# A change to a kernel

A Trainium2 kernel in raw Bass for eight cores. Each change is traced through the code before it is run; then its result is given, and at the end why.

## The inputs

The reference program's inputs, by name, type and shape, before any split over the cores:

~~~text
L0_attn_x: float32 [16, 2048, 1024]
L0_attn_Wk: float32 [1024, 1024]
L0_attn_Wq: float32 [1024, 1024]
L0_attn_Wv: float32 [1024, 1024]
L0_attn_Wo: float32 [1024, 1024]
L0_attn_bo: float32 [1024]
L0_ffn_w1: float32 [4096, 1024]
L0_ffn_conv_w: float32 [4096, 1, 3]
L0_ffn_conv_b: float32 [4096]
L0_ffn_w2: float32 [1024, 4096]
~~~

## The kernel

This version passes the check below. Parts that the changes do not touch are left out, as marked.

~~~python
import numpy as np
import ml_dtypes
import concourse.bass as bass
import concourse.mybir as mybir
from concourse.bass_utils import run_bass_kernel_spmd
F32 = mybir.dt.float32
BF16 = mybir.dt.bfloat16
I16 = mybir.dt.int16
FP8 = mybir.dt.float8e4
ALU = mybir.AluOpType
AF = mybir.ActivationFunctionType
AX = mybir.AxisListType
C_RND = 1.5 * 2.0 ** 23
N_CORES = 8
NSEQ = 2
L = 2048
NB = L // 128
TT = 512
NT = L // TT
NTB = TT // 128
NG = NSEQ * NT
D = 1024
KC = 8
NPAIR = 8
M = 64
GRP = L // M
DH = 4096
NHC = 32
ITERS = 6
EPS_LN = 1e-5
NPC = 16
LAG = 3
BF = ml_dtypes.bfloat16
MAX_GROUPS = ((0, 8), (8, 16), (16, 24), (24, 30), (30, 32))
MAX_AFTER = {g[1] - 1: i for i, g in enumerate(MAX_GROUPS)}
A_FROM, A_TO = 2, 25
def a_slots(hc):
    n = A_TO - A_FROM
    lo, hi = hc - A_FROM, hc - A_FROM + 1
    if hc < A_FROM or hc >= A_TO:
        return range(0)
    return range(lo * NHC // n, hi * NHC // n)
class Own:
    def __init__(self, eng, sem):
        self.eng = eng
        self.sem = sem
        self.n = 0
    def inc(self, ins):
        ins.then_inc(self.sem, 1)
        self.n += 1
        return self.n
    def wait(self, n=None):
        self.eng.wait_ge(self.sem, self.n if n is None else n)
class Kernel:
    def __init__(self):
# ... lines 56 to 63 left out
            def _(sp):
                self.sp_program(sp)
            @block.tensor
            def _(pe):
                self.pe_program(pe)
            @block.vector
            def _(ve):
                self.dve_program(ve)
            @block.scalar
            def _(ac):
                self.act_program(ac)
            @block.gpsimd
            def _(gp):
                self.gp_program(gp)
    def dram(self, name, shape, dt, kind="Internal"):
        return self.nc.dram_tensor(name, list(shape), dt, kind=kind).ap()
    def inp(self, name, shape, dt):
        return self.dram(name, shape, dt, kind="ExternalInput")
    def host_const(self, name, arr, dt):
        self.hosts[name] = arr
        return self.inp(name, arr.shape, dt)
# ... lines 85 to 103 left out
        self.xq_sp = self.dram("xq_sp", [NG, 128, KC, TT], BF16)
# ... lines 105 to 108 left out
    def on_chip(self):
        nc = self.nc
        def sb(name, f, dt):
            return nc.alloc_sbuf_tensor(name, [128, f], dt).ap()
        hx = self.hx = sb("hx", 16384, F32)
        ag = self.ag = sb("ag", 8192, F32)
        wr = self.wr = sb("wr", 16384, F32)
        rs = self.rs = sb("rs", 10760, F32)
        self.pb = [nc.alloc_psum_tensor("pb%d" % i, [128, 512], F32).ap()
# ... lines 118 to 124 left out
        self.cw2 = sb("cw2_sb", 3 * NHC, F32)
        self.cb = sb("cb_sb", NHC, F32)
# ... lines 127 to 134 left out
        def c(i, n=1):
            return cell[:, i:i + n]
# ... lines 137 to 159 left out
        self.sc2 = [c(184, 4), c(188, 4)]
        self.xnT = hx[:, 0:8192].bitcast(BF16)
        self.v = hx[:, 8192:16384].bitcast(BF16)
        self.a1 = ag[:, 0:4096].bitcast(BF16)
        self.a3 = ag[:, 4096:8192].bitcast(BF16)
# ... lines 165 to 190 left out
        self.pP = rs[:, 5120:5632]
        self.u = rs[:, 5632:6144]
        self.y = rs[:, 6144:6656]
        self.blk = rs[:, 6656:6784]
        self.p3 = rs[:, 6912:7936].bitcast(BF16)
        self.p3t = rs[:, 7936:8960].bitcast(BF16)
        self.w1f = wr[:, 0:8192].bitcast(FP8)
        self.w2f = wr[:, 8192:16384].bitcast(FP8)
        self.h2q = ag.bitcast(BF16)
        self.hb = [rs[:, 0:514], rs[:, 516:1030]]
        self.accA = [rs[:, 1032:1544], rs[:, 1544:2056]]
        self.accB = rs[:, 2056:2568]
        self.macc = rs[:, 2568:3080]
        self.qa = [rs[:, 3080 + i * 256:3336 + i * 256].bitcast(I16)
                   for i in (0, 1)]
        self.xa = [rs[:, 3592 + i * 512:4104 + i * 512] for i in range(4)]
        self.invbc = [rs[:, 5640 + i * 512:6152 + i * 512] for i in (0, 1)]
        self.xq = [rs[:, 6664 + i * 2048:8712 + i * 2048].bitcast(BF16)
                   for i in (0, 1)]
    def h2s(self, i):
        return self.hx[:, i * 512:(i + 1) * 512]
    def semaphores(self):
        names = """own_dve own_gp bar const ones blk bo
        w_v w_q w_k w_kt w_qt w_o inv_st inv_ld
        x_ld0 x_ld1 x_ld2 ln_mv ln_rstd ln_xn ln_z ln_rd ln_q ln_tx ln_tq ln_ex
        ln_eq ln_seam xl xq_st v_ps v_ev0 v_ev1
        xlb ql_ps kl_ps qbd kbd kl_ev s2_ps s2_nm s2_exp x2_ev xt_ps xt_ev c_ps
        w0_ps w0_ev u_ev0 w2_ps w2_ev w2_dv w34_ps w_nx p_nx u_ps u_ev
        a3_ps a3_ev0 a3_ev1 a1_ps a1_ev0 a1_ev1
        l3_ps l3_mx l3_nm p3_exp p3_tp p3_cp o_ps o_ev zt_ps zt_ev g_ps g_ev0
        g_ev1
        l_ps l_nm l_exp l_sm l_tp l_cp a_ps xb_ld0 xb_ld1 xb_bo xa_add xa_st0
        xa_st1
        wa_ld0 wa_ld1 wa_abs tot_ps wsc wt_ld0 wt_ld1 wt_dv wt_st0 wt_st1
        w1_ld w2_ld xq_ld0 xq_ld1 iv_ld0 iv_ld1 h_ps sm_ps h_ev h_edge h_a1 h_a3
        h_si mx m_tp m_dg m_bc q_ti q_cv ya yb ev_a ev_b r_ld0 r_ld1 r_ld2 r_ld3
        o_st0 o_st1 o_st2 o_st3""".split()
        self.S = {n: self.nc.alloc_semaphore(name=n) for n in names}
    def barrier(self, eng, who):
        self.n_bar[who] = self.n_bar.get(who, 0) + 1
        eng.drain().then_inc(self.S["bar"], 1)
        eng.wait_ge(self.S["bar"], 5 * self.n_bar[who])
    def sp_program(self, sp):
        S = self.S
        for dst, src in ((self.idb, self.idb_d), (self.idf, self.idf_d),
                         (self.eye, self.eye_d), (self.cw, self.cw_d),
                         (self.cb, self.cb_d)):
            sp.dma_start(out=dst, in_=src).then_inc(S["const"], 16)
        for b in range(NB + LAG):
            self.sp_ln(sp, 0, b)
# ... lines 241 to 246 left out
        sp.dma_start(out=self.blk, in_=self.blk_d).then_inc(S["blk"], 16)
# ... lines 248 to 266 left out
        sp.dma_start(out=self.blk, in_=self.blk_d).then_inc(S["blk"], 16)
# ... lines 268 to 274 left out
        for i in range(4):
            sp.dma_start(out=self.w1f.bitcast(BF16)[:, i * 4096:(i + 1) * 4096],
                         in_=self.w1_sp[:, i * 4096:(i + 1) * 4096]
                         ).then_inc(S["w1_ld"], 16)
        self.sp_xb_load(sp, 1, 0)
        for i in range(NB + 1):
# ... lines 281 to 288 left out
        for i in range(4):
            sp.dma_start(out=self.w2f.bitcast(BF16)[:, i * 4096:(i + 1) * 4096],
                         in_=self.w2_sp[:, i * 4096:(i + 1) * 4096]
                         ).then_inc(S["w2_ld"], 16)
        self.sp_xa_wait(sp, 1)
        sp.wait_ge(S["inv_st"], 32)
        self.barrier(sp, "sp")
        self.sp_ffn(sp)
    def sp_ln(self, sp, s, b):
        S = self.S
        if b < NB:
            g = s * NB + b
            if g >= 3:
                sp.wait_ge(S["ln_q"], g - 2)
            sp.dma_start(out=self.xt[g % 3],
                         in_=self.x_d[s, b * 128:b * 128 + 128, :]
                         ).then_inc(S["x_ld%d" % (g % 3)], 16)
    def sp_xq_store(self, sp, s, b):
        S = self.S
        if b >= 4 and b % 2 == 0 and (b - 4) // 2 < NB // 2:
            j = (b - 4) // 2
            t, half = divmod(j, 2)
            sp.wait_ge(S["ln_eq"], s * NB + 2 * j + 2)
            sp.dma_start(
                out=self.xq_sp[s * NT + t][:, :, half * 256:half * 256 + 256],
                in_=self.xqst.rearrange("p (kc c) -> p kc c", kc=KC)
            ).then_inc(S["xq_st"], 16)
    def sp_inv(self, sp, s):
        sp.wait_ge(self.S["ln_rd"], NB * (s + 1))
        sp.dma_start(out=self.inv_sp[s].rearrange("b p -> p b"),
                     in_=self.invsx[:, s * NB:(s + 1) * NB],
                     allow_slow_non_contiguous=True).then_inc(self.S["inv_st"], 16)
    def sp_abs_load(self, sp, k):
        S = self.S
        if k >= 2:
            sp.wait_ge(S["wa_abs"], k - 1)
        sp.dma_start(out=self.stg[k % 2], in_=self.weight_piece(k)
                     ).then_inc(S["wa_ld%d" % (k % 2)], 16)
    def weight_piece(self, k):
        if k < NPC:
            kc, half = divmod(k, 2)
            return self.w1_d[kc * 128:(kc + 1) * 128,
                             half * 2048:half * 2048 + 2048]
        k -= NPC
        return self.w2_d[k * 256:k * 256 + 256, :].rearrange(
            "(j p) c -> p j c", p=128)
    def sp_tern_load(self, sp, k):
        S = self.S
        if k >= 2:
            sp.wait_ge(S["wt_st%d" % (k % 2)], 16 * (k // 2))
        else:
            sp.wait_ge(S["wa_abs"], 2 * NPC - 1 + k)
        sp.dma_start(out=self.stg[k % 2], in_=self.weight_piece(k)
                     ).then_inc(S["wt_ld%d" % (k % 2)], 16)
    def sp_tern_store(self, sp, k):
        S = self.S
        dst = self.w1_sp if k < NPC else self.w2_sp
        sp.wait_ge(S["wt_dv"], 2 * (k + 1))
        sp.dma_start(out=dst[:, (k % NPC) * 1024:(k % NPC) * 1024 + 1024
                             ].rearrange("p (h c) -> p h c", h=2),
                     in_=self.stg[k % 2].bitcast(BF16).rearrange(
                         "p (h c) -> p h c", h=2)[:, :, 0:512]
                     ).then_inc(S["wt_st%d" % (k % 2)], 16)
    def sp_xb_load(self, sp, s, i):
        S = self.S
        if i < NB:
            g = s * NB + i
            if g >= 2:
                sp.wait_ge(S["xa_st%d" % (g % 2)], 16 * (g // 2))
            sp.dma_start(out=self.xb[g % 2],
                         in_=self.x_d[s, i * 128:i * 128 + 128, :]
                         ).then_inc(S["xb_ld%d" % (g % 2)], 16)
    def sp_xa_store(self, sp, s, i):
        S = self.S
        if 0 <= i < NB:
            g = s * NB + i
            sp.wait_ge(S["xa_add"], 2 * (g + 1))
            sp.dma_start(out=self.xa_sp[s, i * 128:i * 128 + 128, :],
                         in_=self.xb[g % 2]).then_inc(S["xa_st%d" % (g % 2)], 16)
    def sp_xa_wait(self, sp, s):
        for i in range(2):
            sp.wait_ge(self.S["xa_st%d" % i], 16 * (NB // 2) * (s + 1))
    def sp_xq(self, sp, gt):
        S = self.S
        s, t = divmod(gt, NT)
        if gt >= 2:
            sp.wait_ge(S["h_ps"], NHC * (gt - 1))
        sp.dma_start(out=self.xq[gt % 2].rearrange("p (kc c) -> p kc c", kc=KC),
                     in_=self.xq_sp[gt]).then_inc(S["xq_ld%d" % (gt % 2)], 16)
        if gt >= 2:
            sp.wait_ge(S["h_ev"], NHC * (gt - 1))
        sp.dma_start(
            out=self.invbc[gt % 2],
            in_=self.inv_sp[s, t * NTB:(t + 1) * NTB, :].rearrange(
                "(o b) p -> o (b p)", o=1).broadcast_to([128, TT])
        ).then_inc(S["iv_ld%d" % (gt % 2)], 16)
    def sp_ffn(self, sp):
        S = self.S
        self.sp_xq(sp, 0)
        for s in range(NSEQ):
            for o in (0, 1):
                flat = self.inv_sp[s].rearrange("b p -> (b p)")
                src = flat[512 - o:512 - o + 1025:512].rearrange("(o c) -> o c",
                                                                 o=1)
                sp.dma_start(out=self.invseam[:, s * 6 + o:s * 6 + o + 5:2],
                             in_=src.broadcast_to([128, 3]),
                             allow_slow_non_contiguous=True).then_inc(S["inv_ld"], 16)
        for gt in range(1, NG + 1):
            t = gt - 1
            if gt < NG:
                self.sp_xq(sp, gt)
            if t:
                self.sp_out(sp, t - 1, 1)
            self.sp_res(sp, t, 0)
            self.sp_out(sp, t, 0)
            self.sp_res(sp, t, 1)
        self.sp_out(sp, NG - 1, 1)
        for i in range(4):
            sp.wait_ge(S["o_st%d" % i], 16 * 2 * NG)
    def sp_res(self, sp, gt, half):
        S = self.S
        s, t = divmod(gt, NT)
        for tb in range(NTB):
            n = 2 * gt + half
            if n:
                sp.wait_ge(S["o_st%d" % tb], 16 * n)
            tok = t * TT + tb * 128
            sp.dma_start(out=self.xa[tb],
                         in_=self.xa_sp[s, tok:tok + 128,
                                        half * 512:half * 512 + 512]
                         ).then_inc(S["r_ld%d" % tb], 16)
    def sp_out(self, sp, gt, half):
        S = self.S
        s, t = divmod(gt, NT)
        for tb in range(NTB):
            sp.wait_ge(S["ev_b" if half else "ev_a"], gt * NTB + tb + 1)
            tok = t * TT + tb * 128
            sp.dma_start(out=self.out_d[s, tok:tok + 128,
                                        half * 512:half * 512 + 512],
                         in_=self.xa[tb]).then_inc(S["o_st%d" % tb], 16)
    def pe_program(self, pe):
        S = self.S
# ... lines 431 to 445 left out
    def pe_ln(self, pe, s, b):
        S = self.S
        g = s * NB + b
        pe.wait_ge(S["ln_z"], g + 1)
        if g:
            pe.wait_ge(S["ln_ex"], g)
        for kc in range(KC):
            ins = pe.transpose(self.pbf[5][:, kc * 128:(kc + 1) * 128],
                               self.z2[g % 2][:, kc * 128:(kc + 1) * 128],
# ... lines 455 to 459 left out
        for kc in range(KC):
# ... lines 461 to 464 left out
    def pe_v(self, pe, s, b, half):
        S = self.S
# ... lines 467 to 474 left out
        for kc in range(KC):
# ... lines 476 to 481 left out
    def pe_landmarks(self, pe, s):
        S = self.S
        pb = self.pb
        if s:
            pe.matmul(pb[3][:, 0:2 * NPC], self.ones, self.absacc, start=True,
                      stop=True).then_inc(S["tot_ps"], 1)
        pe.wait_ge(S["xlb"], s + 1)
        for name, slot, bank, sem in (("w_q", 0, 0, "ql_ps"),
# ... lines 490 to 532 left out
        pe.matmul(pb[0], self.blk, self.x2, start=True, stop=True
                  ).then_inc(S["c_ps"], 1)
        pe.wait_ge(S["xt_ev"], s + 1)
        pe.matmul(pb[1], self.blk, self.xT2, start=True, stop=True
                  ).then_inc(S["c_ps"], 1)
# ... lines 538 to 545 left out
    def pe_hop(self, pe, s, it, hop):
        S = self.S
        pb = self.pb
# ... lines 549 to 584 left out
    def pe_third_tp(self, pe, s, pr, q):
        S = self.S
# ... lines 587 to 598 left out
    def pe_third_o(self, pe, s, pr):
        S = self.S
        g = s * NPAIR + pr
        pe.wait_ge(S["p3_cp"], 4 * (g + 1))
        for tb in range(NB):
            ins = pe.matmul(self.pb[7][:, 256:384],
                            self.p3t[:, tb * 128:tb * 128 + 128],
                            self.v[:, tb * D + pr * 128:tb * D + pr * 128 + 128],
                            start=(tb == 0), stop=(tb == NB - 1))
        ins.then_inc(S["o_ps"], 1)
    def pe_third(self, pe, s):
        S = self.S
        pb = self.pb
# ... lines 612 to 668 left out
        for pr in range(NPAIR):
            for h in range(2):
                if pr >= 1:
                    pe.wait_ge(S["g_ev%d" % h], s * NPAIR + pr)
                pe.matmul(pb[5 + h], self.ztbd[:, pr * 128:(pr + 1) * 128],
                          self.slot[0][:, pr * D + h * 512:
                                       pr * D + h * 512 + 512],
                          start=True, stop=True).then_inc(S["g_ps"], 1)
    def pe_first(self, pe, s):
        S = self.S
        pb = self.pb
        for i in range(NB + LAG):
            if i < NB:
                g = s * NB + i
                for h in range(2):
                    if g:
                        pe.wait_ge(S["l_exp"], 2 * (g - 1) + h + 1)
                    for kc in range(KC):
                        ins = pe.matmul(
                            pb[h],
                            self.xnT[:, kc * L + i * 128:kc * L + i * 128 + 128],
                            self.a1[:, kc * D + h * 512:kc * D + h * 512 + 512],
                            start=(kc == 0), stop=(kc == KC - 1))
                    ins.then_inc(S["l_ps"], 1)
            if s == 0 and 2 <= i < NB + 2:
                self.pe_ln(pe, 1, i - 2)
            if s == 0 and i >= LAG:
                self.pe_v(pe, 1, i - LAG, 0)
            if 1 <= i <= NB:
                g = s * NB + i - 1
                pe.wait_ge(S["l_sm"], g + 1)
                if g:
                    pe.wait_ge(S["l_cp"], g)
                for j in range(KC):
                    ins = pe.transpose(self.pbf[2][:, j * 128:(j + 1) * 128],
                                       self.p1[g % 2][:, j * 128:(j + 1) * 128],
                                       self.idb)
                ins.then_inc(S["l_tp"], 1)
            if s == 0 and i >= LAG:
                self.pe_v(pe, 1, i - LAG, 1)
            if 1 <= i <= NB:
# ... lines 710 to 715 left out
                            pb[3 + h], self.s1t[g % 2][:, pr * 128:(pr + 1) * 128],
                            self.g[:, pr * D + h * 512:pr * D + h * 512 + 512],
                            start=(pr == 0), stop=(pr == NPAIR - 1))
                    ins.then_inc(S["a_ps"], 1)
    def pe_ffn(self, pe):
        S = self.S
        pb = self.pb
        pe.wait_ge(S["w1_ld"], 64)
        for gt in range(NG):
            pe.wait_ge(S["xq_ld%d" % (gt % 2)], 16 * (gt // 2 + 1))
            for hc in range(NHC):
                g = gt * NHC + hc
                if g >= 3:
                    pe.wait_ge(S["h_ev"], g - 2)
                for kc in range(KC):
                    ins = pe.matmul(pb[4 + g % 3],
                                    self.w1f[:, kc * DH + hc * 128:
                                             kc * DH + hc * 128 + 128],
                                    self.xq[gt % 2][:, kc * TT:(kc + 1) * TT],
                                    start=(kc == 0), stop=(kc == KC - 1))
                ins.then_inc(S["h_ps"], 1)
                if gt == 0:
                    if hc >= 4:
                        pe.wait_ge(S["h_edge"], hc - 3)
                    for kc in range(KC):
                        ins = pe.matmul(pb[hc % 4][:, 0:12],
                                        self.w1f[:, kc * DH + hc * 128:
                                                 kc * DH + hc * 128 + 128],
                                        self.xqseam[:, kc * 12:kc * 12 + 12],
                                        start=(kc == 0), stop=(kc == KC - 1))
                    ins.then_inc(S["sm_ps"], 1)
                else:
                    for k in a_slots(hc):
                        self.pe_second(pe, gt - 1, 0, k)
            for k in range(NHC):
                if gt:
                    self.pe_second(pe, gt - 1, 1, k)
                if k == 7:
                    pe.wait_ge(S["mx"], gt + 1)
                    for j in range(NTB):
                        ins = pe.transpose(pb[7][:, j * 128:(j + 1) * 128],
                                           self.macc[:, j * 128:(j + 1) * 128],
                                           self.idf)
                    ins.then_inc(S["m_tp"], 1)
                if k == 11:
                    pe.wait_ge(S["m_dg"], gt + 1)
                    pe.matmul(pb[7], self.ones, self.macc, start=True, stop=True
                              ).then_inc(S["m_bc"], 1)
        for half in range(2):
            for k in range(NHC):
                self.pe_second(pe, NG - 1, half, k)
    def pe_second(self, pe, gt, half, hc):
        S = self.S
        if half == 0:
            pe.wait_ge(S["q_cv"], gt * NHC + hc + 1)
            if gt == 0 and hc == 0:
                pe.wait_ge(S["w2_ld"], 64)
                pe.wait_ge(S["h_edge"], NHC)
        for tb in range(NTB):
            if hc == 0 and half:
                pe.wait_ge(S["ev_a"], gt * NTB + tb + 1)
            elif hc == 0 and gt:
                pe.wait_ge(S["ev_b"], (gt - 1) * NTB + tb + 1)
            ins = pe.matmul(self.pb[tb],
                            self.h2q[:, hc * TT + tb * 128:
                                     hc * TT + tb * 128 + 128],
                            self.w2f[:, hc * D + half * 512:
                                     hc * D + half * 512 + 512],
                            start=(hc == 0), stop=(hc == NHC - 1))
        ins.then_inc(S["yb" if half else "ya"], 1)
    def dve_program(self, ve):
        S = self.S
        own = self.dv = Own(ve, S["own_dve"])
        ve.memset(self.crnd_neg, -C_RND)
        ve.memset(self.neghalf, -0.5)
# ... lines 791 to 805 left out
    def dve_ln(self, ve, s, b):
        S, own = self.S, self.dv
# ... lines 808 to 840 left out
        if b >= LAG:
# ... lines 842 to 847 left out
            dst = self.xl.rearrange("p (kc n) -> p kc n", kc=KC)[
                :, :, bb * 4:bb * 4 + 4]
            ve.reduce_sum(dst, src, axis=AX.X).then_inc(S["xl"], 1)
    def dve_v(self, ve, s, b):
        S = self.S
        g = s * NB + b
        ve.wait_ge(S["v_ps"], 2 * g + 2)
        ve.tensor_copy(self.v[:, b * D + 512:b * D + 1024], self.pb[7]
                       ).then_inc(S["v_ev1"], 1)
    def bd(self, dst, h):
        return dst[64 * h:64 * h + 64, :].rearrange(
            "p (pr c) -> p pr c", pr=NPAIR)[:, :, 64 * h:64 * h + 64]
    def v3(self, a):
        return a.rearrange("p (pr m) -> p pr m", pr=NPAIR)
    def dve_landmarks(self, ve, s):
        S, own = self.S, self.dv
        pb, v3 = self.pb, self.v3
# ... lines 865 to 894 left out
        own.inc(ve.reduce_max(self.s2m, v3(pb[2]), axis=AX.X))
# ... lines 896 to 912 left out
        own.inc(ve.reduce_max(self.cmx, v3(pb[0]), axis=AX.X))
        ve.wait_ge(S["c_ps"], 2 * s + 2)
        own.inc(ve.reduce_max(self.rmx, v3(pb[1]), axis=AX.X))
# ... lines 916 to 926 left out
    def dve_a3(self, ve, s, pr):
        S = self.S
        g = s * NPAIR + pr
        ve.wait_ge(S["a3_ps"], 2 * g + 1)
        ve.tensor_copy(self.a3[:, pr * D:pr * D + 512], self.pb[4 + 2 * (pr % 2)]
                       ).then_inc(S["a3_ev0"], 1)
    def w_of(self, i):
        return self.ww.rearrange("p (pr c) -> p pr c", pr=NPAIR)[
            :, :, i * M:(i + 1) * M]
    def w34(self, h, i):
        return self.pb[5 + h].rearrange("p (pr c) -> p pr c", pr=4)[
            :, :, i * M:(i + 1) * M]
    def dve_hop(self, ve, s, it, part):
        S, own = self.S, self.dv
# ... lines 941 to 972 left out
                def q(a):
                    return a[:, hs].rearrange("p (pr m) -> p pr m", pr=4)
# ... lines 975 to 993 left out
    def dve_abs(self, ve, k):
        S = self.S
        ve.wait_ge(S["wa_ld%d" % (k % 2)], 16 * (k // 2 + 1))
        ve.reduce_sum(self.absacc[:, k:k + 1], self.stg[k % 2], axis=AX.X,
                      apply_absolute_value=True).then_inc(S["wa_abs"], 1)
    def dve_tern(self, ve, k):
        S = self.S
# ... lines 1001 to 1011 left out
    def dve_prep(self, ve, s, k):
        if s == 0:
            self.dve_abs(ve, k)
        else:
            self.dve_tern(ve, k)
    def dve_third_cp(self, ve, s, pr, q):
        S = self.S
        g = s * NPAIR + pr
        ve.wait_ge(S["p3_tp"], 4 * g + q + 1)
        if g:
            ve.wait_ge(S["o_ps"], g)
        ve.tensor_copy(self.p3t[:, q * 512:q * 512 + 512], self.pbf[7][:, 0:512]
                       ).then_inc(S["p3_cp"], 1)
    def dve_third_o(self, ve, s, pr):
        S, own = self.S, self.dv
# ... lines 1027 to 1040 left out
        S, own = self.S, self.dv
# ... lines 1042 to 1081 left out
    def a1_of(self, pr, h):
        return self.a1.rearrange("p (kc c) -> p kc c", kc=KC)[
            :, 4 * h:4 * h + 4, pr * 128:(pr + 1) * 128]
    def dve_first(self, ve, s):
        S, own = self.S, self.dv
        pb = self.pb
        for i in range(NB + LAG):
            if i < NB:
                g = s * NB + i
                for h in range(2):
                    ve.wait_ge(S["l_ps"], 2 * g + h + 1)
                    own.inc(ve.reduce_max(self.rm1[h], pb[h], axis=AX.X))
                    own.wait()
                    if g:
# ... lines 1096 to 1100 left out
            if i < NB:
                p1 = self.p1[g % 2].rearrange("p (h m) -> p h m", m=M)
                ve.wait_ge(S["l_exp"], 2 * g + 2)
                own.inc(ve.reduce_sum(self.ssum, p1, axis=AX.X))
                own.wait()
                own.inc(ve.reciprocal(self.srec, self.ssum))
# ... lines 1107 to 1110 left out
                self.dve_prep(ve, s, NPC + i)
            if s == 0 and i >= LAG:
                self.dve_v(ve, 1, i - LAG)
            if 1 <= i <= NB:
                g = s * NB + i - 1
                ve.wait_ge(S["xb_bo"], g + 1)
                for h in range(2):
                    ve.wait_ge(S["a_ps"], 2 * g + h + 1)
                    xb = self.xb[g % 2][:, h * 512:h * 512 + 512]
                    ve.tensor_tensor(xb, pb[3 + h], xb, ALU.add
                                     ).then_inc(S["xa_add"], 1)
    def dve_ffn(self, ve):
        S, own = self.S, self.dv
        pb = self.pb
        zero = self.seam.rearrange("p (hs c) -> p hs c", c=8)[:, :, 0:8:7]
        own.inc(ve.memset(zero, 0.0))
        own.wait()
        ve.wait_ge(S["inv_ld"], 64)
        for gt in range(NG):
            ve.wait_ge(S["iv_ld%d" % (gt % 2)], 16 * (gt // 2 + 1))
            self.dve_scale(ve, gt, 0)
            for hc in range(NHC):
                g = gt * NHC + hc
                h, a = self.hb[hc % 2], self.accA[hc % 2]
                if hc + 1 < NHC:
                    self.dve_scale(ve, gt, hc + 1)
                ve.wait_ge(S["h_edge"], g + 1)
                ve.wait_ge(S["h_a1"], g + 1)
                if g:
                    ve.wait_ge(S["h_a3"], g)
                own.inc(ve.scalar_tensor_tensor(
                    self.accB, h[:, 0:TT], self.cw2[:, 3 * hc:3 * hc + 1], a,
                    ALU.mult, ALU.add))
                own.wait()
                ve.scalar_tensor_tensor(
                    a, h[:, 2:TT + 2], self.cw2[:, 3 * hc + 2:3 * hc + 3],
                    self.accB, ALU.mult, ALU.add).then_inc(S["h_a3"], 1)
                if hc >= 2 and hc - 2 in MAX_AFTER:
                    self.dve_max(ve, gt, MAX_AFTER[hc - 2])
                if gt and hc == A_TO + 1:
                    self.dve_out(ve, gt - 1, 0)
            self.dve_max(ve, gt, len(MAX_GROUPS) - 1)
            self.dve_quant(ve, gt)
            if gt:
                self.dve_out(ve, gt - 1, 1)
        self.dve_out(ve, NG - 1, 0)
        self.dve_out(ve, NG - 1, 1)
    def dve_scale(self, ve, gt, hc):
        S, own = self.S, self.dv
        g = gt * NHC + hc
        s, t = divmod(gt, NT)
        h = self.hb[hc % 2]
        ve.wait_ge(S["h_ps"], g + 1)
        if g >= 2:
            ve.wait_ge(S["h_a1"], g - 1)
            ve.wait_ge(S["h_a3"], g - 1)
        ve.tensor_tensor(h[:, 1:TT + 1], self.pb[4 + g % 3],
                         self.invbc[gt % 2], ALU.mult).then_inc(S["h_ev"], 1)
        if gt == 0:
            ve.wait_ge(S["sm_ps"], hc + 1)
            own.inc(ve.tensor_tensor(
                self.seam[:, hc * 16:hc * 16 + 16].rearrange(
                    "p (s c) -> p s c", s=2)[:, :, 1:7],
                self.pb[hc % 4][:, 0:12].rearrange(
                    "p (s c) -> p s c", s=2), self.invseam.rearrange(
                    "p (s c) -> p s c", s=2), ALU.mult))
            own.wait()
        c = hc * 16 + s * 8 + 2 * t
        ve.tensor_copy(h[:, 0:TT + 2:TT + 1], self.seam[:, c:c + 2]
                       ).then_inc(S["h_edge"], 1)
    def dve_max(self, ve, gt, i):
        S, own = self.S, self.dv
        lo, hi = MAX_GROUPS[i]
        ve.wait_ge(S["h_si"], gt * NHC + hi)
        ve.wait_ge(S["h_a3"], gt * NHC + min(hi + 2, NHC))
        src = self.hx[:, lo * 512:hi * 512].rearrange("p (n c) -> p c n",
                                                      n=hi - lo)
        if i == 0:
            if gt:
                ve.wait_ge(S["m_bc"], gt)
            own.inc(ve.tensor_reduce(self.macc, src, AX.X, ALU.max,
                                     apply_absolute_value=True))
            own.wait()
            return
        own.inc(ve.tensor_reduce(self.accB, src, AX.X, ALU.max,
                                 apply_absolute_value=True))
        own.wait()
        ins = ve.tensor_tensor(self.macc, self.macc, self.accB, ALU.max)
        if i == len(MAX_GROUPS) - 1:
            ins.then_inc(S["mx"], 1)
            ve.wait_ge(S["mx"], gt + 1)
        else:
            own.inc(ins)
            own.wait()
    def dve_quant(self, ve, gt):
        S, own = self.S, self.dv
        ve.wait_ge(S["m_tp"], gt + 1)
        own.inc(ve.reduce_max(self.qmax, self.pb[7].rearrange(
            "p (j c) -> p j c", j=NTB), axis=AX.X, apply_absolute_value=True))
        own.wait()
        own.inc(ve.tensor_scalar(self.cl2, self.qmax, 1e-5, None, ALU.max))
        own.wait()
        own.inc(ve.reciprocal(self.r2, self.cl2))
        own.wait()
        own.inc(ve.tensor_scalar(self.s127, self.r2, 127.0, None, ALU.mult))
        own.wait()
        ve.tensor_tensor(
            self.macc.rearrange("p (j c) -> p j c", j=NTB),
            self.idf[:, None, :].broadcast_to([128, NTB, 128]),
            self.s127[:, :, None].broadcast_to([128, NTB, 128]), ALU.mult
        ).then_inc(S["m_dg"], 1)
        own.inc(ve.tensor_scalar(self.sc2[gt % 2], self.cl2, 1.0 / 127.0,
                                 self.meanw[:, 1:2], ALU.mult, ALU.mult))
        own.wait()
        ve.wait_ge(S["m_bc"], gt + 1)
        for hc in range(NHC):
            g = gt * NHC + hc
            if g >= 2:
                ve.wait_ge(S["q_cv"], g - 1)
            ve.tensor_tensor(self.qa[hc % 2], self.h2s(hc), self.pb[7], ALU.mult
                             ).then_inc(S["q_ti"], 1)
    def dve_out(self, ve, gt, half):
        S = self.S
        ve.wait_ge(S["yb" if half else "ya"], NHC * (gt + 1))
        for tb in range(NTB):
            ve.wait_ge(S["r_ld%d" % tb], 16 * (2 * gt + half + 1))
            ve.scalar_tensor_tensor(self.xa[tb], self.pb[tb],
                                    self.sc2[gt % 2][:, tb:tb + 1], self.xa[tb],
                                    ALU.mult, ALU.add
                                    ).then_inc(S["ev_b" if half else "ev_a"], 1)
    def act_program(self, ac):
        S = self.S
# ... lines 1243 to 1256 left out
    def act_ln(self, ac, s, b):
        S = self.S
# ... lines 1259 to 1272 left out
        if 1 <= b <= NB:
# ... lines 1274 to 1277 left out
            ac.activation(self.xqb[g % 2], self.xt[g % 3], AF.Identity,
                          bias=self.crnd_neg).then_inc(S["ln_q"], 1)
        if 2 <= b <= NB + 1:
            g = s * NB + b - 2
# ... lines 1282 to 1293 left out
            elif bb % 4 == 3 and bb != NB - 1:
                j = s * 6 + 2 * (bb // 4) + 1
                ac.copy(seam[:, :, j:j + 1], src[:, :, 127:128]
                        ).then_inc(S["ln_seam"], 1)
            ac.copy(st[:, :, o:o + 128], src).then_inc(S["ln_eq"], 1)
    def act_v(self, ac, s, b):
        S = self.S
        g = s * NB + b
        ac.wait_ge(S["v_ps"], 2 * g + 1)
        ac.copy(self.v[:, b * D:b * D + 512], self.pb[7]
                ).then_inc(S["v_ev0"], 1)
    def act_landmarks(self, ac, s):
        S = self.S
# ... lines 1307 to 1318 left out
    def act_hop(self, ac, s, it, part):
        S = self.S
        k = s * ITERS + it
        if part == 0:
            ac.wait_ge(S["w2_ps"], k + 1)
            if it:
                ac.wait_ge(S["w34_ps"], k)
                ac.wait_ge(S["w2_dv"], k)
            ac.copy(self.w_of(1), self.v3(self.pb[4])).then_inc(S["w2_ev"], 1)
        else:
            ac.wait_ge(S["u_ps"], k + 1)
            ac.copy(self.u, self.pb[5]).then_inc(S["u_ev"], 1)
    def act_third(self, ac, s):
        S = self.S
        hop = 0
        for pr in range(NPAIR):
            g = s * NPAIR + pr
            for n4 in range(4):
                if hop < 3 * ITERS and hop % 3 != 1:
                    self.act_hop(ac, s, hop // 3, hop % 3)
                hop += 1
            ac.wait_ge(S["l3_nm"], g + 1)
            for n4 in range(4):
                if g:
                    ac.wait_ge(S["p3_tp"], 4 * (g - 1) + n4 + 1)
                if g >= 2 and n4 == 0:
                    ac.wait_ge(S["o_ev"], 2 * (g - 1))
                ac.activation(self.p3[:, n4 * 512:n4 * 512 + 512], self.pb[n4],
                              AF.Exp, bias=self.nmax3,
                              accum_out=self.rs3[g % 2][:, n4:n4 + 1]
                              ).then_inc(S["p3_exp"], 1)
# ... lines 1350 to 1357 left out
    def act_first(self, ac, s):
        S = self.S
        for i in range(NB + LAG):
            if i < NB:
                g = s * NB + i
                for h in range(2):
                    ac.wait_ge(S["l_nm"], 2 * g + h + 1)
                    if g >= 2 and h == 0:
                        ac.wait_ge(S["l_tp"], g - 1)
                    ac.activation(self.p1[g % 2][:, h * 512:h * 512 + 512],
                                  self.pb[h], AF.Exp, bias=self.nm1[h]
                                  ).then_inc(S["l_exp"], 1)
            if s == 0:
# ... lines 1371 to 1373 left out
            if 1 <= i <= NB:
                g = s * NB + i - 1
                ac.wait_ge(S["l_tp"], g + 1)
                if g >= 2:
                    ac.wait_ge(S["a_ps"], 2 * (g - 1))
                ac.copy(self.s1t[g % 2], self.pbf[2]).then_inc(S["l_cp"], 1)
    def act_ffn(self, ac):
        S = self.S
        for gt in range(NG):
            self.act_centre(ac, gt, 0)
            for hc in range(NHC):
                g = gt * NHC + hc
                if hc + 1 < NHC:
                    self.act_centre(ac, gt, hc + 1)
                ac.wait_ge(S["h_a3"], g + 1)
                ac.activation(self.h2s(hc), self.accA[hc % 2], AF.Silu
                              ).then_inc(S["h_si"], 1)
            for hc in range(NHC):
                g = gt * NHC + hc
                ac.wait_ge(S["q_ti"], g + 1)
                if gt:
                    ac.wait_ge(S["yb"], (gt - 1) * NHC + hc + 1)
                ac.copy(self.h2q[:, hc * TT:(hc + 1) * TT], self.qa[hc % 2]
                        ).then_inc(S["q_cv"], 1)
    def act_centre(self, ac, gt, hc):
        S = self.S
        g = gt * NHC + hc
        ac.wait_ge(S["h_ev"], g + 1)
        if g >= 2:
            ac.wait_ge(S["h_si"], g - 1)
        ac.activation(self.accA[hc % 2], self.hb[hc % 2][:, 1:TT + 1],
                      AF.Identity, bias=self.cb[:, hc:hc + 1],
                      scale=self.cw2[:, 3 * hc + 1:3 * hc + 2]
                      ).then_inc(S["h_a1"], 1)
    def gp_program(self, gp):
        S = self.S
        own = self.gv = Own(gp, S["own_gp"])
        self.gp_weight(gp, "Wv", self.slot[2], "w_v")
        self.gp_weight(gp, "Wq", self.slot[0], "w_q")
        self.gp_weight(gp, "Wk", self.slot[1], "w_k")
        gp.wait_ge(S["ones"], 1)
        for b in range(NB + LAG):
            self.gp_ln(gp, 0, b)
            if b == 4:
                self.gp_weight(gp, "WkT", self.a1, "w_kt")
        self.barrier(gp, "gp")
        for s in range(NSEQ):
            if s:
                gp.wait_ge(S["ql_ps"], s + 1)
                self.gp_weight(gp, "WkT", self.slot[0], "w_kt")
            gp.wait_ge(S["kl_ps"], s + 1)
            self.gp_weight(gp, "WqT", self.slot[1], "w_qt")
            if s == 0:
                gp.wait_ge(S["ql_ps"], 1)
            else:
                gp.wait_ge(S["a3_ps"], 2 * NPAIR * (s + 1))
            self.gp_weight(gp, "Wo", self.slot[0], "w_o")
            self.barrier(gp, "gp")
            gp.dma_start(out=self.bo_bc, in_=self.bo_d.broadcast_to([128, D])
                         ).then_inc(S["bo"], 16)
            gp.wait_ge(S["bo"], 16 * (s + 1))
            if s == 0:
                self.gp_weight(gp, "Wq", self.slot[0], "w_q")
                self.gp_weight(gp, "Wk", self.slot[1], "w_k")
            for i in range(NB + LAG):
                if s == 0:
                    self.gp_ln(gp, 1, i)
                if i < NB:
                    g = s * NB + i
                    gp.wait_ge(S["xb_ld%d" % (g % 2)], 16 * (g // 2 + 1))
                    gp.tensor_tensor(self.xb[g % 2], self.xb[g % 2], self.bo_bc,
                                     ALU.add).then_inc(S["xb_bo"], 1)
            self.barrier(gp, "gp")
    def gp_weight(self, gp, name, dst, sem):
        gp.dma_start(out=dst.rearrange("p (k c) -> p k c", k=8),
                     in_=self.w_d[name].rearrange("(k p) c -> p k c", p=128)
                     ).then_inc(self.S[sem], 16)
    def gp_ln(self, gp, s, b):
        S, own = self.S, self.gv
        if b < NB:
            g = s * NB + b
            gp.wait_ge(S["ln_mv"], g + 1)
            own.inc(gp.tensor_scalar(self.vareps[g % 2], self.mv[g % 2][:, 1:2],
                                     EPS_LN, None, ALU.add))
            own.wait()
            if g >= 2:
# ... lines 1460 to 1463 left out
def _host_prep(inputs):
    def f(name):
        return np.asarray(inputs[name], dtype=np.float32)
    x = np.ascontiguousarray(f("L0_attn_x"))
    conv_w = f("L0_ffn_conv_w")
# ... lines 1469 to 1471 left out
    for hc in range(NHC):
# ... lines 1473 to 1487 left out
    }
    return x, base
def kernel(**inputs):
    x, base = _host_prep(inputs)
    k = Kernel()
    in_maps = []
    for c in range(N_CORES):
        m = dict(base)
        m.update(k.hosts)
        m["x"] = np.ascontiguousarray(x[c * NSEQ:(c + 1) * NSEQ])
        in_maps.append(m)
    res = run_bass_kernel_spmd(k.nc, in_maps, core_ids=list(range(N_CORES)))
    out = np.concatenate([np.asarray(r["out"]) for r in res.results], axis=0)
    return out.astype(np.float32)
~~~

## The check

Each version is built for the chip and then run in the instruction-level simulator with its race detector on. The run must end, and the outputs must be finite and agree with the reference within bounds. A version can fail by a data race, a semaphore race, a deadlock, NaN or inf, wrong values, a read of memory that it has not written, or a refusal by the build. The simulator fills memory that was never written with NaN and refuses most reads of bytes that still belong to an earlier tile. The race detector takes semaphore waits and drains, with what follows from them, as order. Queue order serves between TensorE's matmuls and transposes, except in the row-tile case below; on another engine it does not order a compute instruction's write after an earlier compute instruction's read, whatever the distance. It also counts as data races, when nothing orders them, two engines on one PSUM bank and 32-partition quadrant, reads included; two matmuls from different row tiles of one tiling mode into one bank and quadrant; and two Pool instructions in which different Q7 cores both read or both write the same 16 partitions, the cores being counted from each operand's start partition. A wait on an engine's compute instruction covers its earlier compute instructions. Most reads of SBUF or PSUM bytes last written under another tensor's name are refused, padding included.

## Change 1, to the kernel above

~~~diff
--- before.py
+++ after.py
@@ -31,8 +31,6 @@
 NPC = 16
 LAG = 3
 BF = ml_dtypes.bfloat16
-MAX_GROUPS = ((0, 8), (8, 16), (16, 24), (24, 30), (30, 32))
-MAX_AFTER = {g[1] - 1: i for i, g in enumerate(MAX_GROUPS)}
 A_FROM, A_TO = 2, 25
 def a_slots(hc):
     n = A_TO - A_FROM
@@ -197,16 +195,16 @@
         self.w1f = wr[:, 0:8192].bitcast(FP8)
         self.w2f = wr[:, 8192:16384].bitcast(FP8)
         self.h2q = ag.bitcast(BF16)
-        self.hb = [rs[:, 0:514], rs[:, 516:1030]]
-        self.accA = [rs[:, 1032:1544], rs[:, 1544:2056]]
-        self.accB = rs[:, 2056:2568]
-        self.macc = rs[:, 2568:3080]
-        self.qa = [rs[:, 3080 + i * 256:3336 + i * 256].bitcast(I16)
+        self.hb = [rs[:, i * 514:(i + 1) * 514] for i in range(3)]
+        self.accA = [rs[:, 1542 + i * 512:2054 + i * 512] for i in range(3)]
+        self.accB = [rs[:, 3078 + i * 512:3590 + i * 512] for i in (0, 1)]
+        self.macc = rs[:, 4102:4614]
+        self.absb = [rs[:, 4614 + i * 512:5126 + i * 512] for i in (0, 1)]
+        self.qa = [rs[:, 5638 + i * 256:5894 + i * 256].bitcast(I16)
                    for i in (0, 1)]
-        self.xa = [rs[:, 3592 + i * 512:4104 + i * 512] for i in range(4)]
-        self.invbc = [rs[:, 5640 + i * 512:6152 + i * 512] for i in (0, 1)]
-        self.xq = [rs[:, 6664 + i * 2048:8712 + i * 2048].bitcast(BF16)
-                   for i in (0, 1)]
+        self.xa = [rs[:, 6150 + i * 512:6662 + i * 512] for i in range(4)]
+        self.invbc = rs[:, 8198:8710]
+        self.xq = rs[:, 8710:10758].bitcast(BF16)
     def h2s(self, i):
         return self.hx[:, i * 512:(i + 1) * 512]
     def semaphores(self):
@@ -222,8 +220,8 @@
         l_ps l_nm l_exp l_sm l_tp l_cp a_ps xb_ld0 xb_ld1 xb_bo xa_add xa_st0
         xa_st1
         wa_ld0 wa_ld1 wa_abs tot_ps wsc wt_ld0 wt_ld1 wt_dv wt_st0 wt_st1
-        w1_ld w2_ld xq_ld0 xq_ld1 iv_ld0 iv_ld1 h_ps sm_ps h_ev h_edge h_a1 h_a3
-        h_si mx m_tp m_dg m_bc q_ti q_cv ya yb ev_a ev_b r_ld0 r_ld1 r_ld2 r_ld3
+        w1_ld w2_ld xq_ld iv_ld h_ps sm_ps h_ev h_edge h_a1 h_a3
+        h_t1 h_p2 h_si h_ab h_mx m_tp m_dg m_bc q_ti q_cv ya yb ev_a ev_b r_ld0 r_ld1 r_ld2 r_ld3
         o_st0 o_st1 o_st2 o_st3""".split()
         self.S = {n: self.nc.alloc_semaphore(name=n) for n in names}
     def barrier(self, eng, who):
@@ -371,17 +369,17 @@
     def sp_xq(self, sp, gt):
         S = self.S
         s, t = divmod(gt, NT)
-        if gt >= 2:
-            sp.wait_ge(S["h_ps"], NHC * (gt - 1))
-        sp.dma_start(out=self.xq[gt % 2].rearrange("p (kc c) -> p kc c", kc=KC),
-                     in_=self.xq_sp[gt]).then_inc(S["xq_ld%d" % (gt % 2)], 16)
-        if gt >= 2:
-            sp.wait_ge(S["h_ev"], NHC * (gt - 1))
+        if gt:
+            sp.wait_ge(S["h_ps"], NHC * gt)
+        sp.dma_start(out=self.xq.rearrange("p (kc c) -> p kc c", kc=KC),
+                     in_=self.xq_sp[gt]).then_inc(S["xq_ld"], 16)
+        if gt:
+            sp.wait_ge(S["h_ev"], NHC * gt)
         sp.dma_start(
-            out=self.invbc[gt % 2],
+            out=self.invbc,
             in_=self.inv_sp[s, t * NTB:(t + 1) * NTB, :].rearrange(
                 "(o b) p -> o (b p)", o=1).broadcast_to([128, TT])
-        ).then_inc(S["iv_ld%d" % (gt % 2)], 16)
+        ).then_inc(S["iv_ld"], 16)
     def sp_ffn(self, sp):
         S = self.S
         self.sp_xq(sp, 0)
@@ -393,15 +391,15 @@
                 sp.dma_start(out=self.invseam[:, s * 6 + o:s * 6 + o + 5:2],
                              in_=src.broadcast_to([128, 3]),
                              allow_slow_non_contiguous=True).then_inc(S["inv_ld"], 16)
-        for gt in range(1, NG + 1):
-            t = gt - 1
-            if gt < NG:
-                self.sp_xq(sp, gt)
+        self.sp_xq(sp, 1)
+        for t in range(NG):
             if t:
                 self.sp_out(sp, t - 1, 1)
             self.sp_res(sp, t, 0)
             self.sp_out(sp, t, 0)
             self.sp_res(sp, t, 1)
+            if t + 2 < NG:
+                self.sp_xq(sp, t + 2)
         self.sp_out(sp, NG - 1, 1)
         for i in range(4):
             sp.wait_ge(S["o_st%d" % i], 16 * 2 * NG)
@@ -722,7 +720,7 @@
         pb = self.pb
         pe.wait_ge(S["w1_ld"], 64)
         for gt in range(NG):
-            pe.wait_ge(S["xq_ld%d" % (gt % 2)], 16 * (gt // 2 + 1))
+            pe.wait_ge(S["xq_ld"], 16 * (gt + 1))
             for hc in range(NHC):
                 g = gt * NHC + hc
                 if g >= 3:
@@ -731,7 +729,7 @@
                     ins = pe.matmul(pb[4 + g % 3],
                                     self.w1f[:, kc * DH + hc * 128:
                                              kc * DH + hc * 128 + 128],
-                                    self.xq[gt % 2][:, kc * TT:(kc + 1) * TT],
+                                    self.xq[:, kc * TT:(kc + 1) * TT],
                                     start=(kc == 0), stop=(kc == KC - 1))
                 ins.then_inc(S["h_ps"], 1)
                 if gt == 0:
@@ -751,7 +749,7 @@
                 if gt:
                     self.pe_second(pe, gt - 1, 1, k)
                 if k == 7:
-                    pe.wait_ge(S["mx"], gt + 1)
+                    pe.wait_ge(S["h_mx"], 31 * (gt + 1))
                     for j in range(NTB):
                         ins = pe.transpose(pb[7][:, j * 128:(j + 1) * 128],
                                            self.macc[:, j * 128:(j + 1) * 128],
@@ -1127,29 +1125,24 @@
         own.wait()
         ve.wait_ge(S["inv_ld"], 64)
         for gt in range(NG):
-            ve.wait_ge(S["iv_ld%d" % (gt % 2)], 16 * (gt // 2 + 1))
+            ve.wait_ge(S["iv_ld"], 16 * (gt + 1))
             self.dve_scale(ve, gt, 0)
             for hc in range(NHC):
                 g = gt * NHC + hc
-                h, a = self.hb[hc % 2], self.accA[hc % 2]
+                h, a = self.hb[g % 3], self.accA[g % 3]
                 if hc + 1 < NHC:
                     self.dve_scale(ve, gt, hc + 1)
                 ve.wait_ge(S["h_edge"], g + 1)
                 ve.wait_ge(S["h_a1"], g + 1)
-                if g:
-                    ve.wait_ge(S["h_a3"], g)
-                own.inc(ve.scalar_tensor_tensor(
-                    self.accB, h[:, 0:TT], self.cw2[:, 3 * hc:3 * hc + 1], a,
-                    ALU.mult, ALU.add))
-                own.wait()
                 ve.scalar_tensor_tensor(
-                    a, h[:, 2:TT + 2], self.cw2[:, 3 * hc + 2:3 * hc + 3],
-                    self.accB, ALU.mult, ALU.add).then_inc(S["h_a3"], 1)
-                if hc >= 2 and hc - 2 in MAX_AFTER:
-                    self.dve_max(ve, gt, MAX_AFTER[hc - 2])
+                    a, h[:, 0:TT], self.cw2[:, 3 * hc:3 * hc + 1], a, ALU.mult,
+                    ALU.add).then_inc(S["h_t1"], 1)
+                if hc >= 3:
+                    self.dve_max(ve, gt, hc - 2)
                 if gt and hc == A_TO + 1:
                     self.dve_out(ve, gt - 1, 0)
-            self.dve_max(ve, gt, len(MAX_GROUPS) - 1)
+            self.dve_max(ve, gt, NHC - 2)
+            self.dve_max(ve, gt, NHC - 1)
             self.dve_quant(ve, gt)
             if gt:
                 self.dve_out(ve, gt - 1, 1)
@@ -1159,13 +1152,12 @@
         S, own = self.S, self.dv
         g = gt * NHC + hc
         s, t = divmod(gt, NT)
-        h = self.hb[hc % 2]
+        h = self.hb[g % 3]
         ve.wait_ge(S["h_ps"], g + 1)
-        if g >= 2:
-            ve.wait_ge(S["h_a1"], g - 1)
-            ve.wait_ge(S["h_a3"], g - 1)
-        ve.tensor_tensor(h[:, 1:TT + 1], self.pb[4 + g % 3],
-                         self.invbc[gt % 2], ALU.mult).then_inc(S["h_ev"], 1)
+        if g >= 3:
+            ve.wait_ge(S["h_a3"], g - 2)
+        ve.tensor_tensor(h[:, 1:TT + 1], self.pb[4 + g % 3], self.invbc,
+                         ALU.mult).then_inc(S["h_ev"], 1)
         if gt == 0:
             ve.wait_ge(S["sm_ps"], hc + 1)
             own.inc(ve.tensor_tensor(
@@ -1178,30 +1170,14 @@
         c = hc * 16 + s * 8 + 2 * t
         ve.tensor_copy(h[:, 0:TT + 2:TT + 1], self.seam[:, c:c + 2]
                        ).then_inc(S["h_edge"], 1)
-    def dve_max(self, ve, gt, i):
-        S, own = self.S, self.dv
-        lo, hi = MAX_GROUPS[i]
-        ve.wait_ge(S["h_si"], gt * NHC + hi)
-        ve.wait_ge(S["h_a3"], gt * NHC + min(hi + 2, NHC))
-        src = self.hx[:, lo * 512:hi * 512].rearrange("p (n c) -> p c n",
-                                                      n=hi - lo)
-        if i == 0:
-            if gt:
-                ve.wait_ge(S["m_bc"], gt)
-            own.inc(ve.tensor_reduce(self.macc, src, AX.X, ALU.max,
-                                     apply_absolute_value=True))
-            own.wait()
-            return
-        own.inc(ve.tensor_reduce(self.accB, src, AX.X, ALU.max,
-                                 apply_absolute_value=True))
-        own.wait()
-        ins = ve.tensor_tensor(self.macc, self.macc, self.accB, ALU.max)
-        if i == len(MAX_GROUPS) - 1:
-            ins.then_inc(S["mx"], 1)
-            ve.wait_ge(S["mx"], gt + 1)
-        else:
-            own.inc(ins)
-            own.wait()
+    def dve_max(self, ve, gt, hc):
+        S = self.S
+        n = gt * (NHC - 1) + hc - 1
+        ve.wait_ge(S["h_ab"], gt * NHC + hc + 1)
+        if hc > 1:
+            ve.wait_ge(S["h_mx"], n)
+        ve.tensor_tensor(self.macc, self.macc, self.absb[hc % 2], ALU.max
+                         ).then_inc(S["h_mx"], 1)
     def dve_quant(self, ve, gt):
         S, own = self.S, self.dv
         ve.wait_ge(S["m_tp"], gt + 1)
@@ -1380,14 +1356,11 @@
     def act_ffn(self, ac):
         S = self.S
         for gt in range(NG):
-            self.act_centre(ac, gt, 0)
             for hc in range(NHC):
-                g = gt * NHC + hc
-                if hc + 1 < NHC:
-                    self.act_centre(ac, gt, hc + 1)
-                ac.wait_ge(S["h_a3"], g + 1)
-                ac.activation(self.h2s(hc), self.accA[hc % 2], AF.Silu
-                              ).then_inc(S["h_si"], 1)
+                self.act_right(ac, gt, hc)
+                if hc:
+                    self.act_silu(ac, gt, hc - 1)
+            self.act_silu(ac, gt, NHC - 1)
             for hc in range(NHC):
                 g = gt * NHC + hc
                 ac.wait_ge(S["q_ti"], g + 1)
@@ -1395,16 +1368,31 @@
                     ac.wait_ge(S["yb"], (gt - 1) * NHC + hc + 1)
                 ac.copy(self.h2q[:, hc * TT:(hc + 1) * TT], self.qa[hc % 2]
                         ).then_inc(S["q_cv"], 1)
-    def act_centre(self, ac, gt, hc):
+    def act_silu(self, ac, gt, hc):
         S = self.S
         g = gt * NHC + hc
-        ac.wait_ge(S["h_ev"], g + 1)
+        ac.wait_ge(S["h_a3"], g + 1)
+        ac.activation(self.h2s(hc), self.accA[g % 3], AF.Silu
+                      ).then_inc(S["h_si"], 1)
+        ac.wait_ge(S["h_si"], g + 1)
+        if hc == 0:
+            if gt:
+                ac.wait_ge(S["m_bc"], gt)
+            dst = self.macc
+        else:
+            dst = self.absb[hc % 2]
+            if hc >= 3:
+                ac.wait_ge(S["h_mx"], gt * (NHC - 1) + hc - 2)
+        ac.activation(dst, self.h2s(hc), AF.Abs).then_inc(S["h_ab"], 1)
+    def act_right(self, ac, gt, hc):
+        S = self.S
+        g = gt * NHC + hc
+        ac.wait_ge(S["h_edge"], g + 1)
         if g >= 2:
-            ac.wait_ge(S["h_si"], g - 1)
-        ac.activation(self.accA[hc % 2], self.hb[hc % 2][:, 1:TT + 1],
-                      AF.Identity, bias=self.cb[:, hc:hc + 1],
-                      scale=self.cw2[:, 3 * hc + 1:3 * hc + 2]
-                      ).then_inc(S["h_a1"], 1)
+            ac.wait_ge(S["h_a3"], g - 1)
+        ac.activation(self.accB[g % 2], self.hb[g % 3][:, 2:TT + 2], AF.Copy,
+                      scale=self.cw2[:, 3 * hc + 2:3 * hc + 3]
+                      ).then_inc(S["h_p2"], 1)
     def gp_program(self, gp):
         S = self.S
         own = self.gv = Own(gp, S["own_gp"])
@@ -1444,6 +1432,24 @@
                     gp.tensor_tensor(self.xb[g % 2], self.xb[g % 2], self.bo_bc,
                                      ALU.add).then_inc(S["xb_bo"], 1)
             self.barrier(gp, "gp")
+        self.gp_centre(gp, 0)
+        for g in range(NG * NHC):
+            if g + 1 < NG * NHC:
+                self.gp_centre(gp, g + 1)
+            gp.wait_ge(S["h_t1"], g + 1)
+            gp.wait_ge(S["h_p2"], g + 1)
+            gp.tensor_tensor(self.accA[g % 3], self.accA[g % 3],
+                             self.accB[g % 2], ALU.add).then_inc(S["h_a3"], 1)
+    def gp_centre(self, gp, g):
+        S = self.S
+        hc = g % NHC
+        gp.wait_ge(S["h_ev"], g + 1)
+        if g >= 3:
+            gp.wait_ge(S["h_si"], g - 2)
+        gp.tensor_scalar(self.accA[g % 3], self.hb[g % 3][:, 1:TT + 1],
+                         self.cw2[:, 3 * hc + 1:3 * hc + 2],
+                         self.cb[:, hc:hc + 1], ALU.mult, ALU.add
+                         ).then_inc(S["h_a1"], 1)
     def gp_weight(self, gp, name, dst, sem):
         gp.dma_start(out=dst.rearrange("p (k c) -> p k c", k=8),
                      in_=self.w_d[name].rearrange("(k p) c -> p k c", p=128)
~~~

### Trace

1. Hunks in order.
 - `MAX_GROUPS`, `MAX_AFTER` removed.
 - `rs` layout recut: `hb`, `accA` x3, `accB`, `absb` x2, one `macc`, one `invbc`, one `xq`.
 - Semaphores: `mx` and the paired `xq_ld`/`iv_ld` go; `xq_ld`, `iv_ld`, `h_t1`, `h_p2`, `h_ab`, `h_mx` come.
 - `sp_xq`, `sp_ffn`: single buffers, loads reordered.
 - `pe_ffn`: `xq_ld`, and `h_mx` at 31*(gt+1).
 - `dve_ffn`, `dve_scale`, `dve_max`: index g%3, one tap on DVE, a running maximum per chunk.
 - `act_ffn`: `act_right`, `act_silu` with an Abs.
 - `gp_program`: `gp_centre` and the final add on Pool.

2. Layout of `rs`. `hb` 0..1542, `accA` ..3078, `accB` ..4102, `macc` ..4614, `absb` ..5638, `qa` ..6150, `xa` ..8198, `invbc` ..8710, `xq` ..10758. The tensor has 10760 columns and no ranges overlap. Earlier phases' use of `rs` ends before the barrier that every printed program meets ahead of the FFN; Pool's last `self.barrier(gp, "gp")` precedes its new loop.

3. Single `xq` and `invbc`. Is a load able to overwrite data in use? `sp.wait_ge(S["h_ps"], NHC * gt)` covers all PE reads of the previous tile, and `h_ev` at `NHC * gt` covers all DVE reads of `invbc`. PE waits `16 * (gt + 1)`; the next increment is issued only after matmuls that stood behind the earlier wait, so no two loads on one semaphore are in flight together. That closes race and ambiguous count.

4. SP order. `sp_xq(1)` waits h_ps 32 and h_ev 32 after the `invseam` loads are issued, so DVE's `inv_ld` wait at 64 is not behind it. Then res(0,0), out(0,0), res(0,1), xq(2). out(0,0) needs `ev_a`, issued in gt=1 at hc=26, with xq(1) already issued. xq(2) waits h_ps 64, before which nothing depends on xq(2). The last `sp_xq` is at t=5 for tile 7. SP adds no cycle by itself.

5. `hb[g%3]`. Three readers: Pool columns 1..512, DVE 0..511, ACT 2..513. `dve_scale` waits `h_a3` at g-2, the add of g-3. That add waits `h_t1` and `h_p2` of g-3 and follows Pool's centre of g-3, so all three reads are covered. The edge copy touches columns 0 and 513 only, outside Pool's read. ACT and DVE wait on `h_edge`. Closed.

6. `accA`, `accB`. Centre g waits `h_si` at g-2, the Silu of g-3, which itself waited for the add of g-3. DVE's in-place tap waits `h_a1`; Pool's add waits `h_t1`, `h_p2`; Silu waits `h_a3`. `act_right` waits `h_a3` at g-1, so the add of g-2 has read `accB[g%2]`. Ordered.

7. `macc`, `absb`. `dve_max` runs for hc = 1..31, 31 increments a tile: hc=1 has n=31*gt, hc=31 has n=31*gt+30. ACT overwriting `absb` at hc=3 waits h_mx 31*gt+1, the maximum for hc=1. For hc=1, 2 of the next tile, `m_bc` at gt already follows h_mx 31*gt. ACT's write of `macc` waits the same `m_bc`. PE's 31*(gt+1) is the right total. The Abs reads `h2s` behind ACT's own `h_si` wait. Closed.

8. Operands. Pool touches SBUF only: `hb`, `accA`, `accB`, `cw2`, `cb`; no PSUM. Its two pointer scalars are both F32. All Pool operands start at partition 0, so each Q7 core stays on its own 16 partitions. ACT's Copy takes a per-partition `scale`; the Trainium skill (ScalarE: Activation LUTs) gives scale as an immediate or a [128,1] pointer, and names abs and copy among the functions in every table set. No refusal is seen.

9. Liveness, first trips. Pool: centre(0) needs h_ev 1, from `dve_scale(gt,0)`. Pool then runs centre(1), which needs h_ev 2; DVE issues scale(1) before tap 0, so it arrives. Tap 0 needs h_a1 1, present. ACT right(0) needs h_edge 1. Add(0) follows, h_a3=1. ACT right(1), silu(0), abs(0) follow.
 Middle trip g=10: centre(11) needs h_ev 12 and h_si 9; scale(11) on DVE needs h_a3 9, add(8) done; silu(8) needs only add(8). It moves.

10. Liveness at the tile end, g=31. Pool's loop reads `if g + 1 < NG * NHC: self.gp_centre(gp, g + 1)`, with no tile boundary. At g=31 it issues centre(32) before add(31), and centre(32) waits `gp.wait_ge(S["h_ev"], 33)`.
 Who gives the 33rd `h_ev`? `dve_scale` runs ahead only under `if hc + 1 < NHC`, so in tile 0 it ends at hc=31 with h_ev=32. The 33rd is `self.dve_scale(ve, gt, 0)` at the head of gt=1.

11. Can DVE reach gt=1? At hc=31 it issues tap 31 (h_a1 32 came from centre(31), issued at g=30) and `dve_max(29)`. Then `self.dve_max(ve, gt, NHC - 2)` needs h_ab 31, which silu/abs(30) give after add(30); that is possible. Then `self.dve_max(ve, gt, NHC - 1)` waits `h_ab` at 32.
 h_ab 32 is ACT's abs(31), behind `ac.wait_ge(S["h_a3"], 32)` in `act_silu`. The 32nd h_a3 is add(31) on Pool, which stands behind centre(32) in Pool's queue.
 So Pool waits for DVE's scale(32), DVE for ACT's abs(31), ACT for Pool's add(31). The Trainium skill (PSUM page) calls the GpSimdE queue strict FIFO, so the add cannot pass the waiting centre.

12. Does any other source break the cycle? `h_ev`, `h_ab` and `h_a3` each have a single incrementing line. PE at k=7 waits h_mx 31 and joins the stall; SP has issued xq(1) and then waits in out(0,0) on `ev_a`. Nothing frees it.

13. Weighing. Buffers and counts before g=31 are ordered, with `hb` reuse the most delicate and closed by `h_a3` at g-2. The three-way wait at the end of tile 0 occurs on every schedule. The forecast is a hang before any output is stored.

Verdict before the run: it deadlocks (chance of passing: 3 in 100).

### Result

The version deadlocked.

~~~text
DeadlockException: Deadlock detected!
simulate(): machine quiescent with 5 timeline(s) still parked — deadlock:
  Core 0: DVE waits for ACT, ACT waits for PL, PL waits for DVE.
  Core 0: DVE is stuck at I-14277 (EventSemaphore, just before kernel.py:1179): h_ab (Sem213) is 31 and must be >= 32. ACT I-18516 (Activation, kernel.py:1386) would add 1, but comes 4 instructions after I-18512, where ACT is stuck; 224 more instructions would add to it.
  Core 0: ACT is stuck at I-18512 (EventSemaphore, just before kernel.py:1375): h_a3 (Sem209) is 31 and must be >= 32. PL I-21509 (TensorTensor, kernel.py:1441) would add 1, but comes 5 instructions after I-21504, where PL is stuck; 224 more instructions would add to it.
  Core 0: PL is stuck at I-21504 (EventSemaphore, just before kernel.py:1449): h_ev (Sem206) is 32 and must be >= 33. DVE I-14358 (TensorTensor, kernel.py:1159) would add 1, but comes 81 instructions after I-14277, where DVE is stuck; 223 more instructions would add to it.
  Core 0: PE is stuck at I-6758 (EventSemaphore, just before kernel.py:754): h_mx (Sem214) is 30 and must be >= 31. DVE I-14279 (TensorTensor, kernel.py:1179) would add 1, but comes 2 instructions after I-14277, where DVE is stuck; 217 more instructions would add to it.
  Core 0: SP is stuck at I-511 (EventSemaphore, just before kernel.py:424): ev_a (Sem222) is 0 and must be >= 1. DVE I-14622 (TensorScalarPtr, kernel.py:1213) would add 1, but comes 345 instructions after I-14277, where DVE is stuck; 31 more instructions would add to it.
~~~

## Trying a fix

Steps 10 and 11 found this fault. DVE's `h_ab` 32, ACT's `h_a3` 32 and PL's `h_ev` 33 are their three waits; PL's is the centre of chunk 32, ahead of add 31. The repair must put that add first, keeping look-ahead inside each tile.

~~~diff
--- before.py
+++ after.py
@@ -1433,7 +1433,8 @@
                                      ALU.add).then_inc(S["xb_bo"], 1)
             self.barrier(gp, "gp")
-        self.gp_centre(gp, 0)
         for g in range(NG * NHC):
-            if g + 1 < NG * NHC:
+            if g % NHC == 0:
+                self.gp_centre(gp, g)
+            if (g + 1) % NHC:
                 self.gp_centre(gp, g + 1)
             gp.wait_ge(S["h_t1"], g + 1)
~~~

Add 31 now waits only for its own tap and right product, so ACT reaches Abs 31 and DVE the next tile. Each chunk is still centred once, and `h_a1` and `h_a3` keep their order and totals. The same boundary recurs at all seven later tile changes and is covered. The risk is a race or a value error in tiles never reached before, such as in `macc` or `absb` reuse; the recounted waits order both. Chance of passing: 91 in 100.

The patched version passed the check.

The run confirms that the ring at the tile change is gone and that the later tiles finish in the simulator with values in bounds; the patched version was not run on a chip. The patch cures the fault. It gives up no overlap that could be had, since centre(32) could not finish ahead of add(31). The forecast's "all seven later tile changes" is wrong: eight tiles have seven changes in all, six after this one.

## Why change 1 failed

A lookahead may wait only for work that its producer can issue before it needs the instruction queued behind the lookahead. Before the change, ACT's centres ran ahead under `if hc + 1 < NHC:`, the same bound as DVE's `dve_scale`, so no centre of the next tile stood in front of work on the old one. The flat Pool loop dropped that bound.

The rule comes from the code, plus the PSUM page's statement that the GpSimdE queue is strict FIFO. On a chip the same waits could never be met, so the kernel would hang (not run).

The trace in hindsight. The forecast before the run was right, and by the true cause. Steps 10 and 11 decided it, and they hold. Step 12's side claims about PE and SP also match the message. Step 9's "silu(8) needs only add(8)" is too narrow: on ACT it also stands behind right(9) and abs(7), which wait for `h_edge` 10 and `h_mx` 5; neither depends on chunk 11, so the step's conclusion holds. Step 2's claim that earlier use of `rs` ends before the barrier rests on left-out lines, since the barrier calls of PE, DVE and ACT are not printed. The patched version keeps the layouts, counts and operands of steps 2 to 8, so its pass settles those doubts for the simulator only.

To carry over. When work with a lookahead moves to another engine, check at each outer-loop boundary that the producer can issue what the lookahead waits for without needing the work queued behind it. Otherwise the prefetch's wait can stand ahead of the instruction that the producer needs in order to reach the next tile.
